# GNN kernel: chunk means held in PSUM, the feature product split into thirds, and warm-up matmuls on the tensor engine in the second edge pass

A Trainium2 kernel in raw Bass, reviewed for correctness before it was run.

## The reference

~~~python
import numpy as np
import jax
import jax.numpy as jnp
def _softmax(x, axis=-1):
    return jax.nn.softmax(x, axis=axis)
def _gelu(x):
    return jax.nn.gelu(x, approximate=True)
def _silu(x):
    return jax.nn.silu(x)
def _sigmoid(x):
    return jax.nn.sigmoid(x)
def _layernorm(x, axis=-1, eps=1e-05):
    m = jnp.mean(x, axis=axis, keepdims=True)
    v = jnp.var(x, axis=axis, keepdims=True)
    return (x - m) / jnp.sqrt(v + eps)
def _scatter_add(tgt, idx, src, axis=0):
    return tgt.at[idx].add(src)
def _segment_sum(src, seg, n):
    return jax.ops.segment_sum(src, seg, n)
kernel_name = 'mk_gnn_resnorm_d2_gnn_r64_92fd05'
def setup_inputs(seed: int=0):
    np.random.seed(seed)
    _w = jnp.asarray
    def _rec_inputs():
        import jax
        import jax.numpy as jnp
        _gk = jax.random.key(seed)
        x = -0.000202 + 1 * jax.random.normal(jax.random.fold_in(_gk, 1), (100000, 64), jnp.float32)
        src = jax.random.randint(jax.random.fold_in(_gk, 2), (50000,), 0, 100000, jnp.int32)
        dst = jax.random.randint(jax.random.fold_in(_gk, 3), (50000,), 0, 100000, jnp.int32)
        _o = jnp.argsort(dst, stable=True)
        src = src[_o]
        dst = dst[_o]
        edge_weight = jax.random.uniform(jax.random.fold_in(_gk, 13), (50000,), jnp.float32, 0.0, 0.999999)
        return (x, src, dst, edge_weight)
    x, src, dst, edge_weight = _rec_inputs()
    def _L0_gnn_setup():
        import jax, jax.numpy as jnp
        import numpy as np
        N_NODES = 100000
        N_EDGES = 1250000
        D_FEAT = 64
        D_OUT = 64
        LEAKY_ALPHA = 0.2
        L2_EPS = 1e-12
        key = jax.random.key(seed)
        ks = jax.random.split(key, 8)
        features = jax.random.normal(ks[0], (N_NODES, D_FEAT), dtype=jnp.float32)
        src = jax.random.randint(ks[1], (N_EDGES,), 0, N_NODES, dtype=jnp.int32)
        dst = jax.random.randint(ks[2], (N_EDGES,), 0, N_NODES, dtype=jnp.int32)
        edge_weight = jax.random.uniform(ks[3], (N_EDGES,), dtype=jnp.float32)
        scale = 1.0 / np.sqrt(D_FEAT)
        W1 = jax.random.normal(ks[4], (D_FEAT, D_OUT), dtype=jnp.float32) * scale
        W2 = jax.random.normal(ks[5], (D_FEAT, D_OUT), dtype=jnp.float32) * scale
        b1 = jax.random.normal(ks[6], (1, D_OUT), dtype=jnp.float32) * scale
        b2 = jax.random.normal(ks[7], (1, D_OUT), dtype=jnp.float32) * scale
        return {'features': features, 'src': src, 'dst': dst, 'edge_weight': edge_weight, 'W1': W1, 'W2': W2, 'b1': b1, 'b2': b2}
    _L0_gnn_all = _L0_gnn_setup()
    _L0_gnn_in = {k: v for k, v in _L0_gnn_all.items() if k in ('W1', 'W2', 'b1', 'b2')}
    del _L0_gnn_all
    def _L1_gnn_setup():
        import jax, jax.numpy as jnp
        import numpy as np
        EPS_L2 = 1e-12
        def _ffn(h, W1, b1, W2, b2):
            h = jax.nn.gelu(h @ W1 + b1, approximate=False)
            h = jax.nn.gelu(h @ W2 + b2, approximate=False)
            return h
        key = jax.random.key(seed)
        ks = jax.random.split(key, 8)
        N, E, D = (50000, 15625, 64)
        x = jax.random.normal(ks[0], (N, D), dtype=jnp.float32)
        edges = jax.random.randint(ks[1], (2, E), 0, N, dtype=jnp.int32)
        edge_weights = jax.random.uniform(ks[2], (E,), dtype=jnp.float32)
        s = 1.0 / np.sqrt(D)
        W1p = jax.random.normal(ks[3], (D, D), dtype=jnp.float32) * s
        b1p = jnp.zeros((D,), jnp.float32)
        W2p = jax.random.normal(ks[4], (D, D), dtype=jnp.float32) * s
        b2p = jnp.zeros((D,), jnp.float32)
        W1u = jax.random.normal(ks[5], (2 * D, D), dtype=jnp.float32) * (1.0 / np.sqrt(2 * D))
        b1u = jnp.zeros((D,), jnp.float32)
        W2u = jax.random.normal(ks[6], (D, D), dtype=jnp.float32) * s
        b2u = jnp.zeros((D,), jnp.float32)
        return {'x': x, 'edges': edges, 'edge_weights': edge_weights, 'W1p': W1p, 'b1p': b1p, 'W2p': W2p, 'b2p': b2p, 'W1u': W1u, 'b1u': b1u, 'W2u': W2u, 'b2u': b2u}
    _L1_gnn_all = _L1_gnn_setup()
    _L1_gnn_in = {k: v for k, v in _L1_gnn_all.items() if k in ('W1p', 'b1p', 'W2p', 'b2p', 'W1u', 'b1u', 'W2u', 'b2u')}
    del _L1_gnn_all
    return {'x': x, 'src': src, 'dst': dst, 'edge_weight': edge_weight, 'L0_gnn_W1': _L0_gnn_in['W1'], 'L0_gnn_W2': _L0_gnn_in['W2'], 'L0_gnn_b1': _L0_gnn_in['b1'], 'L0_gnn_b2': _L0_gnn_in['b2'], 'L1_gnn_W1p': _L1_gnn_in['W1p'], 'L1_gnn_b1p': _L1_gnn_in['b1p'], 'L1_gnn_W2p': _L1_gnn_in['W2p'], 'L1_gnn_b2p': _L1_gnn_in['b2p'], 'L1_gnn_W1u': _L1_gnn_in['W1u'], 'L1_gnn_b1u': _L1_gnn_in['b1u'], 'L1_gnn_W2u': _L1_gnn_in['W2u'], 'L1_gnn_b2u': _L1_gnn_in['b2u']}
def reference(x, src, dst, edge_weight, L0_gnn_W1, L0_gnn_W2, L0_gnn_b1, L0_gnn_b2, L1_gnn_W1p, L1_gnn_b1p, L1_gnn_W2p, L1_gnn_b2p, L1_gnn_W1u, L1_gnn_b1u, L1_gnn_W2u, L1_gnn_b2u):
    import jax
    import jax.numpy as jnp
    def _L0_gnn_ref(features, src, dst, edge_weight, W1, W2, b1, b2):
        import jax, jax.numpy as jnp
        import numpy as np
        N_NODES = 100000
        N_EDGES = 1250000
        D_FEAT = 64
        D_OUT = 64
        LEAKY_ALPHA = 0.2
        L2_EPS = 1e-12
        messages = features[src] * edge_weight[:, None]
        aggregated = jax.ops.segment_sum(messages, dst, num_segments=N_NODES)
        act = lambda x: jax.nn.leaky_relu(x, negative_slope=LEAKY_ALPHA)
        out = act(features * aggregated @ W1 + b1) + act(aggregated @ W2 + b2)
        sq = jnp.sum(out * out, axis=1, keepdims=True)
        return out * jax.lax.rsqrt(jnp.maximum(sq, L2_EPS))
    def _L1_gnn_ref(x, edges, edge_weights, W1p, b1p, W2p, b2p, W1u, b1u, W2u, b2u):
        import jax, jax.numpy as jnp
        import numpy as np
        EPS_L2 = 1e-12
        def _ffn(h, W1, b1, W2, b2):
            h = jax.nn.gelu(h @ W1 + b1, approximate=False)
            h = jax.nn.gelu(h @ W2 + b2, approximate=False)
            return h
        num_nodes = x.shape[0]
        node_indices, neighbour_indices = (edges[0], edges[1])
        nbr = x[neighbour_indices]
        messages = _ffn(nbr, W1p, b1p, W2p, b2p) * edge_weights[:, None]
        agg = jax.ops.segment_sum(messages, node_indices, num_segments=num_nodes)
        h = jnp.concatenate([x, agg], axis=1)
        out = _ffn(h, W1u, b1u, W2u, b2u)
        sq = jnp.sum(out * out, axis=-1, keepdims=True)
        out = out * jax.lax.rsqrt(jnp.maximum(sq, EPS_L2))
        return out
    edge_index = jnp.stack([src, dst])
    x = _layernorm(x + _L0_gnn_ref(x, src, dst, edge_weight, L0_gnn_W1, L0_gnn_W2, L0_gnn_b1, L0_gnn_b2), axis=-1)
    x = _layernorm(x + _L1_gnn_ref(x, edge_index, edge_weight, L1_gnn_W1p, L1_gnn_b1p, L1_gnn_W2p, L1_gnn_b2p, L1_gnn_W1u, L1_gnn_b1u, L1_gnn_W2u, L1_gnn_b2u), axis=-1)
    return x
_drawn_inputs = setup_inputs
def setup_inputs(seed=0):
    import zlib
    import numpy as np
    out = dict(_drawn_inputs(seed))
    spreads = {'L1_gnn_b1p': (0.0, 2.0),
     'L1_gnn_b2p': (0.0, 2.0),
     'L1_gnn_b1u': (0.0, 0.444),
     'L1_gnn_b2u': (0.0, 0.316)}
    factors = {'L1_gnn_W1p': 3.472, 'L1_gnn_W2p': 3.193}
    for name, (base, spread) in spreads.items():
        noise = np.random.default_rng([zlib.crc32(name.encode()), seed]).standard_normal(out[name].shape)
        drawn = base * np.exp(spread * noise) if base else spread * noise
        out[name] = jnp.asarray(drawn.astype(out[name].dtype))
    for name, factor in factors.items():
        out[name] = (out[name] * factor).astype(out[name].dtype)
    return out
~~~

## The kernel before

This version passed the check below.

Parts that the change does not touch are left out, as marked.

~~~python
import numpy as np
import concourse.bass as bass
from concourse import mybir
from contextlib import ExitStack
F32 = mybir.dt.float32
I32 = mybir.dt.int32
ALU = mybir.AluOpType
ACT = mybir.ActivationFunctionType
AX_X = mybir.AxisListType.X
P = 128
D = 64
WT = 4
G = 8
R = WT + G
CR = P * G
GH = G // 2
M8 = D + 1
PAD = 640
ZR = 32
JOIN = 4
L2_EPS = 1e-12
LN_EPS = 1e-5
SLOPE = 0.2
RSQRT_SEED = 0x5F3759DF
# ... lines 25 to 29 left out
def gnn_kernel(nc, x, src, dst, edge_weight, w1a, w2a, b1a, b2a, w1p, b1p, w2p, b2p, w1u, b1u, w2u, b2u, out):
    N = x.shape[0]
    E = src.shape[0]
    EC = E // P
    ER = E - EC * P
    NWIN = -(-E // (WT * P))
    TILES = NWIN * WT
    FILLED = EC + (ER > 0)
    MISSING = TILES - FILLED
    assert EC < TILES and MISSING < WT
    NCH = -(-N // CR)
    TAIL = N - (NCH - 1) * CR
    TG = next(g for g in range(G, 0, -1) if TAIL % g == 0 and TAIL // g <= P)
    TP = TAIL // TG
    STEPS = max(NWIN, NCH)
    EARLY = 30 * WT
    BEFORE_SCATTER = 3
    SPAN = ((1, 2, 3, 4), tuple(b % JOIN + 1 for b in range(WT)))
    JW = sum(SPAN[1])
    table = nc.dram_tensor("table", (3 * N + PAD, D), F32, kind="Internal").ap()
    state = nc.dram_tensor("state", (2 * N + PAD, D), F32, kind="Internal").ap()
    joins = nc.dram_tensor("joins", (NWIN, JW, P, P), F32, kind="Internal").ap()
# ... lines 52 to 65 left out
    with ctx:
        def sb(name, shape, dt=F32, c=ctx):
            return c.enter_context(nc.sbuf_tensor(name, shape, dt))
        def pb(name, c, banks=1):
            return c.enter_context(nc.psum_tensor(name, [P, 512] if banks == 1 else [P, banks, 512], F32))
        def sem(name, c=ctx):
            return c.enter_context(nc.semaphore(name))
# ... lines 73 to 93 left out
            weight_loads += [(t[0:D, 0:D], w), (t[D:2 * D, D:2 * D], w)]
        weight_loads += [(wz[0:D, 0:D], w2a), (wz[D:2 * D, D:2 * D], w1a), (wu1[:, :], w1u)]
        for t, b in ((bp1, b1p), (bu1, b1u), (bu2, b2u)):
            for h in range(2):
                weight_loads.append((t[h * D:(h + 1) * D, 0:1], b.rearrange("(f o) -> f o", o=1)))
        weight_loads += [(bz[0:D, 0:1], b2a.rearrange("o f -> f o")), (bz[D:2 * D, 0:1], b1a.rearrange("o f -> f o"))]
        for g in range(WT):
            weight_loads.append((bp2[0:1, g * D:(g + 1) * D], b2p.rearrange("(o f) -> o f", o=1)))
        def first_edges():
            c = ExitStack()
            with c:
                XR, TR, MR = 4, 4, 3
                xg = sb("xg", [P, TILES, D], F32, c)
                xin = [sb(f"xin{s}", [P, G, D], F32, c) for s in range(XR)]
                rows2 = [sb(f"rows2_{s}", [P, G, 2, D], F32, c) for s in range(TR)]
                means = [sb(f"means{s}", [P, G], F32, c) for s in range(2)]
                zeros = sb("zeros", [P, ZR, D], F32, c)
                trash_i = sb("trash_i", [P, WT], I32, c)
                trash = [sb(f"trash{n}", [P, WT], F32, c) for n in range(2)]
                shift = [sb(f"shift{n}", [P, TILES], F32, c) for n in range(2)]
                before = [sb(f"before{n}", [P, TILES], F32, c) for n in range(2)]
                earlier = sb("earlier", [P, WT * P], F32, c)
                weigh = [[sb(f"weigh{n}_{s}", [P, sum(SPAN[n]) * P], F32, c) for s in range(2)] for n in range(2)]
                seen = [sb(f"seen{b}", [P, (b + 1) * P], F32, c) for b in range(WT)]
                ms = [sb(f"ms0_{s}", [P, WT, D], F32, c) for s in range(MR)]
                rowp = [[pb(f"rowp{n}_{s}", c) for s in range(2)] for n in range(2)]
                sums = [pb(f"sums0_{s}", c) for s in range(2)]
                prepared, masks, loaded, loaded2, keyed, padded, shifted = (sem(q) for q in (
                    "prepared", "masks", "loaded", "loaded2", "keyed", "padded", "shifted"))
                weights_in, zeroed, zeroed3 = sem("weights_in"), sem("zeroed"), sem("zeroed3")
                x_in = [sem(f"x_in{s}") for s in range(XR)]
                built = [sem(f"built{s}") for s in range(TR)]
                meaned, centred, copied = sem("meaned"), sem("centred"), sem("copied_x")
                joined = [sem(f"joined{s}") for s in range(2)]
                rows_up, weighed, counted = sem("rows_up0"), sem("weighed0"), sem("counted0")
                gated, indexed, indexed1 = sem("gated0"), sem("indexed0"), sem("indexed1")
                COARSE = EARLY // WT // 4 * 4
                RING = 12
                def arrival(k):
                    if k < COARSE:
                        return k // 4, 16 * WT * 4
                    pair = (k - COARSE) // 2
                    of = min(2, NWIN - COARSE - 2 * pair)
                    missing = MISSING if COARSE + 2 * pair + of == NWIN else 0
                    return COARSE // 4 + pair % RING, 16 * (WT * (2 * (pair // RING) + of) - missing)
                gathered = [sem(f"gathered0_{q}") for q in range(COARSE // 4 + RING)]
                summed, taken, scattered = sem("summed0"), sem("taken0"), sem("scattered0")
                assert NWIN >= NCH
# ... lines 142 to 153 left out
                with nc.Block(no_gpsimd_drain=True) as block:
                    @block.sync
                    def _(sp):
                        def load_x(c):
                            of, p, g = chunk(x, c)
                            wait(sp, centred, c - XR + 1)
                            wait(sp, copied, c - XR + 1)
                            sp.dma_start(xin[c % XR][0:p, 0:g, :], of.rearrange("(g p) f -> p g f", g=g)).then_inc(x_in[c % XR], 16)
                        def store_rows(c):
                            to, p, g = chunk(table_rows[:, D:3 * D], c)
                            sp.wait_ge(centred, c + 1)
                            sp.wait_ge(copied, c + 1)
                            sp.dma_start(to.rearrange("(g p) f -> p g f", g=g),
                                         rows2[c % TR][0:p, 0:g, :, :].rearrange("p g a f -> p g (a f)")).then_inc(built[c % TR], 16)
                        def clear(rows, at, p, g, done):
                            sp.dma_start(rows[at:at + p * g, :].rearrange("(p g) f -> p g f", g=g), zeros[0:p, 0:g, :]).then_inc(done, 16)
                        sp.wait_ge(prepared, 1)
                        sp.dma_start(node[0][:, 0:EC], src[0:EC * P].rearrange("(p t) -> p t", p=P)).then_inc(loaded, 16)
                        if ER:
                            sp.dma_start(node[0][0:ER, EC:EC + 1], src[EC * P:E].rearrange("(p t) -> p t", t=1)).then_inc(loaded, 16)
                        for t, s in ((node[1], dst), (ew, edge_weight)):
                            sp.dma_start(t[:, 0:EC], s[0:EC * P].rearrange("(p t) -> p t", p=P)).then_inc(loaded2, 16)
# ... lines 176 to 202 left out
                    def _(pool):
                        def gather(i):
                            pool.indirect_dma_start(out=xg[:, i, :], out_offset=None, in_=x[:, :],
                                                    in_offset=bass.IndirectOffsetOnAxis(ap=node[0][:, i:i + 1], axis=0),
                                                    ).then_inc(gathered[arrival(i // WT)[0]], 16)
                        def upto(k):
                            return min(EARLY + (TILES - EARLY) * k // (NWIN - 3), FILLED)
                        def scatter(k):
# ... lines 211 to 213 left out
                            for i in range(k * WT, min((k + 1) * WT, FILLED)):
                                b = i % WT
                                pool.indirect_dma_start(out=table[:, :], out_offset=bass.IndirectOffsetOnAxis(ap=sidx[0][:, i:i + 1], axis=0),
                                                        in_=ms[k % MR][:, b, :], in_offset=None, compute_op=ALU.add,
                                                        ).then_inc(scattered, 16)
                        pool.memset(ident[:, :], 0.0).then_inc(masks, 1)
                        pool.memset(earlier[:, :], 1.0).then_inc(masks, 1)
                        pool.wait_ge(masks, 2)
# ... lines 222 to 226 left out
                        pool.iota(trash_i[:, :], pattern=[[P, WT]], base=0, channel_multiplier=1).then_inc(masks, 1)
                        pool.wait_ge(loaded, 16 * (1 + (ER > 0)))
                        for i in range(EARLY):
                            gather(i)
# ... lines 231 to 237 left out
                    def _(pe):
# ... lines 239 to 247 left out
                        def join(k):
                            pe.wait_ge(weighed, turn[0, k] + 1)
                            q, landed = arrival(k)
                            pe.wait_ge(gathered[q], landed)
                            wait(pe, taken, k - 1)
                            for a in range(WT):
# ... lines 254 to 265 left out
                    def _(act):
                        def copy_x(c0):
                            act.wait_ge(x_in[c0 % XR], 16 * (c0 // XR + 1))
                            wait(act, built[c0 % TR], 16 * (c0 // TR))
                            act.activation(rows2[c0 % TR][:, :, 0, :], xin[c0 % XR][:, :, :], ACT.Copy).then_inc(copied, 1)
                        def take(k):
                            act.wait_ge(summed, k + 1)
# ... lines 273 to 281 left out
                                store_join(k)
                                continue
                            if k >= 1:
                                take(k - 1)
                            if k < NCH:
                                copy_x(k)
                        take(NWIN - 1)
                        for s in range(2):
                            act.wait_ge(joined[s], 16 * lies(NWIN, s, 2))
                    @block.vector
                    def _(dve):
                        def build(c0):
                            s = c0 % TR
                            dve.wait_ge(x_in[c0 % XR], 16 * (c0 // XR + 1))
                            wait(dve, centred, c0 - 1)
                            dve.tensor_reduce(means[c0 % 2][:, :], xin[c0 % XR][:, :, :], AX_X, ALU.add).then_inc(meaned, 1)
                            wait(dve, built[s], 16 * (c0 // TR))
                            dve.wait_ge(meaned, c0 + 1)
                            dve.scalar_tensor_tensor(
                                out=rows2[s][:, :, 1, :], in0=means[c0 % 2][:, :].rearrange("p (g o) -> p g o", o=1).to_broadcast([P, G, D]),
                                scalar=-1.0 / D, in1=xin[c0 % XR][:, :, :], op0=ALU.mult, op1=ALU.add).then_inc(centred, 1)
                        def equal_rows(n, k):
                            q = turn[n, k]
                            dve.wait_ge(rows_up, q + 1)
                            if n == 0:
                                wait(dve, summed, k - 1)
                            else:
                                wait(dve, joined[k % 2], 16 * (k // 2))
                            for b in range(WT):
                                i, m = k * WT + b, SPAN[n][b]
                                last = dve.tensor_scalar(block_of(n, k, b), rowp[n][k % 2][:, (b + 1 - m) * P:(b + 1) * P],
                                                         key[n][:, i:i + 1], ew[:, i:i + 1], ALU.is_equal, ALU.mult)
                            last.then_inc(weighed, 1)
                            wait(dve, counted, q)
                            for b in range(WT):
# ... lines 317 to 322 left out
                        def scatter_rows(k):
                            at = slice(k * WT, (k + 1) * WT)
                            dve.wait_ge(counted, turn[0, k] + 1)
                            dve.scalar_tensor_tensor(out=shift[0][:, at], in0=before[0][:, at], scalar=0.0, in1=shift[0][:, at],
                                                     op0=ALU.is_equal, op1=ALU.mult).then_inc(gated, 1)
                            dve.wait_ge(gated, k + 1)
                            dve.tensor_tensor(sidx[0][:, at], shift[0][:, at], trash[0][:, :], ALU.add).then_inc(indexed, 1)
                        def per_tile(t):
                            return t[:, :].rearrange("p (k b) -> p k b", b=WT)
# ... lines 332 to 344 left out
                        dve.tensor_scalar(trash[0][:, :], trash_i[:, :], 3.0 * N + 1, None, ALU.add)
                        dve.tensor_scalar(trash[1][:, :], trash_i[:, :], 2.0 * N + 2, None, ALU.add).then_inc(keyed, 1)
                        dve.wait_ge(prepared, 3)
                        for h in range(2):
# ... lines 349 to 352 left out
                            dve.memset(cenz[r, D:M8], D ** -0.5)
                        dve.wait_ge(loaded, 16 * (1 + (ER > 0)))
                        dve.wait_ge(loaded2, 32 * (1 + (ER > 0)))
                        dve.wait_ge(keyed, 2)
# ... lines 357 to 376 left out
                        dve.scalar_tensor_tensor(out=shift[1][:, :], in0=before[1][:, :], scalar=0.0, in1=shift[1][:, :],
                                                 op0=ALU.is_equal, op1=ALU.mult).then_inc(indexed1, 1)
                        dve.wait_ge(indexed1, 1)
                        dve.tensor_tensor(per_tile(sidx[1]), per_tile(shift[1]),
                                          trash[1][:, :].rearrange("p (o b) -> p o b", o=1).to_broadcast([P, NWIN, WT]),
                                          ALU.add).then_inc(indexed1, 1)
        def second_edges():
            c = ExitStack()
            with c:
                SB, SY, SW, SM = 6, 4, 3, 3
                LEAD = SB + 2
# ... lines 388 to 410 left out
                HALVES = WT // JOIN
# ... lines 412 to 419 left out
                ROUNDS = NWIN + 6
                SPARE = R // 2 * M8
# ... lines 422 to 427 left out
                with nc.Block(no_gpsimd_drain=True) as block:
                    @block.sync
                    def _(sp):
                        def load(i):
                            s = i % SB
                            wait(sp, added, i - SB + 1)
                            rows, p, g = chunk(table_rows, i)
                            sp.dma_start(box[s][0:p, WT:WT + g, :, :].rearrange("p g a f -> p g (a f)"),
                                         rows.rearrange("(g p) f -> p g f", g=g)).then_inc(loaded[s], 16)
                        def load_join(i):
                            wait(sp, summed, i - SW + 1)
# ... lines 439 to 454 left out
                    def _(pool):
                        def gather(at):
                            i, b = divmod(at, WT)
                            if b == 0:
                                wait(pool, added, i - SB + 1)
                            pool.indirect_dma_start(out=box[i % SB][:, b, :, :].rearrange("p a f -> p (a f)"), out_offset=None,
                                                    in_=table_rows[:, :],
                                                    in_offset=bass.IndirectOffsetOnAxis(ap=node[1][:, at:at + 1], axis=0),
                                                    ).then_inc(gathered[i % SB], 16)
                        def upto(k):
                            return min(LEAD * WT + (FILLED - LEAD * WT) * k // (NWIN - 7), FILLED)
                        def scatter(k, h):
# ... lines 467 to 471 left out
                            for b in range(JOIN * h, JOIN * (h + 1)):
# ... lines 473 to 475 left out
                                pool.indirect_dma_start(out=state[:, :], out_offset=bass.IndirectOffsetOnAxis(ap=sidx[1][:, at:at + 1], axis=0),
                                                        in_=ms[k % SM][:, b, :], in_offset=None, compute_op=ALU.add,
                                                        engine_sem=begun if b == 0 else None).then_inc(scattered[h], 16)
                        for at in range(LEAD * WT):
                            gather(at)
                        for k in range(NWIN):
                            for h in range(HALVES):
                                scatter(k, h)
                            for at in range(upto(k), upto(k + 1)):
                                gather(at)
                        for h in range(HALVES):
                            pool.wait_ge(scattered[h], 16 * (JOIN * NWIN - (MISSING if h == HALVES - 1 else 0)))
                    @block.tensor
                    def _(pe):
                        def turn(i, q):
                            n = 3 * i + q
                            wait(pe, turned_in, n - 1)
                            if q == 0:
                                pe.wait_ge(multiplied, i + 1)
                            for g in range(4):
                                last = pe.transpose(turned_p[n % 2][:, g * P:(g + 1) * P],
                                                    box[i % SB][:, 4 * q + g, 0:2, :].rearrange("p a f -> p (a f)"), ident[:, :])
                            last.then_inc(turned, 1)
                        def products(i, q):
                            n = 3 * i + q
                            pe.wait_ge(turned_in, n + 1)
                            wait(pe, leaked, n - 1)
                            pe.matmul(z_p[n % 2][:, :], wz[:, :], turned_s[q][:, :], start=True, stop=True).then_inc(z_up, 1)
                        def outputs(i, b):
                            if b == 0:
                                pe.wait_ge(leaked, 3 * i + 3)
                                wait(pe, added, i)
                                wait(pe, squared, i)
                            for g in range(R // 2):
                                r = b * (R // 2) + g
                                last = pe.matmul(o_p[:, b, g * M8:(g + 1) * M8], leaky[i % 2][r // 4][:, r % 4 * P:(r % 4 + 1) * P],
                                                 cenz[:, :], start=True, stop=True)
                            last.then_inc(o_up, 1)
                        def turn_neighbours(i):
# ... lines 515 to 520 left out
                        def first_product(i):
                            pe.wait_ge(nt_in, i + 1)
                            wait(pe, gelu1, i)
                            pe.matmul(ffn[:, 2 * P:4 * P], wp1[:, :], nt_s[:, :], start=True, stop=True).then_inc(mixed, 1)
                        def second_product(i):
                            pe.wait_ge(gelu1, i + 1)
                            wait(pe, gelu2, i)
                            pe.matmul(ffo[:, 0:WT * D], ones[:, :], bp2[:, :], start=True, stop=False)
                            for q in range(2):
                                last = pe.matmul(ffo[:, q * P:(q + 1) * P], g1[:, q * P:(q + 1) * P], wp2[:, :],
                                                 start=False, stop=q == 1)
                            last.then_inc(mixed2, 1)
                        def join(i):
                            pe.wait_ge(joined[i % SW], 16 * (i // SW + 1))
                            pe.wait_ge(gelu2, i + 1)
                            wait(pe, taken, i)
                            for a in range(WT):
                                until = a // JOIN * JOIN + JOIN
                                for b in range(a, until):
                                    at = sum(SPAN[1][0:b]) + a % JOIN
                                    last = pe.matmul(ffo[:, (WT + a) * D:(WT + a + 1) * D], weigh[i % SW][:, at * P:(at + 1) * P],
                                                     g2[i % 2][:, b * D:(b + 1) * D], start=b == a, stop=b == until - 1)
                            last.then_inc(summed, 1)
                        def of(t, lag, what, *more):
                            if 0 <= t - lag < NWIN:
                                what(t - lag, *more)
                        for t in range(ROUNDS):
                            of(t, 2, products, 2)
                            of(t, 5, join)
                            of(t, 4, turn_neighbours)
                            of(t, 2, outputs, 0)
                            of(t, 2, outputs, 1)
                            of(t, 4, first_product)
                            of(t, 1, turn, 0)
                            of(t, 1, turn, 1)
                            of(t, 1, products, 0)
                            of(t, 1, turn, 2)
                            of(t, 1, products, 1)
                            of(t, 4, second_product)
                    @block.scalar
                    def _(act):
                        def evict(i, q):
                            act.wait_ge(turned, 3 * i + q + 1)
                            wait(act, z_up, 3 * (i - 1) + q + 1)
                            act.activation(turned_s[q][:, :], turned_p[(3 * i + q) % 2][:, :], ACT.Copy).then_inc(turned_in, 1)
                        def slope(i, q):
                            act.wait_ge(z_up, 3 * i + q + 1)
                            wait(act, o_up, 2 * (i - 1))
                            act.activation(leaky[i % 2][q][:, :], z_p[(3 * i + q) % 2][:, :], ACT.Identity, bias=bz2[:, 0:1], scale=SLOPE
                                           ).then_inc(sloped, 1)
                        def square(i):
                            act.wait_ge(o_up, 2 * (i + 1))
                            wait(act, summed_o, i)
                            act.activation(halves(sq_o[:, :, :]), banks(o_p, M8), ACT.Square).then_inc(squared, 1)
# ... lines 575 to 586 left out
                        def second_gelu(i):
                            act.wait_ge(mixed2, i + 1)
                            wait(act, summed, i - 1)
                            act.activation(g2[i % 2][:, :], ffo[:, 0:WT * D], ACT.Gelu).then_inc(gelu2, 1)
                        def take(i):
                            act.wait_ge(summed, i + 1)
# ... lines 593 to 596 left out
                        def of(t, lag, what, *more):
                            if 0 <= t - lag < NWIN:
                                what(t - lag, *more)
                        act.activation(g1[:, 0:1], ident[:, 0:1], ACT.Gelu).then_inc(preset, 1)
                        act.wait_ge(preset, 1)
                        for t in range(ROUNDS):
# ... lines 603 to 607 left out
                            of(t, 2, square)
                            of(t, 1, evict, 0)
                            of(t, 4, first_gelu)
                            of(t, 1, evict, 1)
                            of(t, 1, slope, 0)
                            of(t, 1, evict, 2)
                            of(t, 1, slope, 1)
                    @block.vector
                    def _(dve):
                        links = 0
                        def link(ins):
                            nonlocal links
                            links += 1
                            ins.then_inc(chain, 1)
                            dve.wait_ge(chain, links)
                        def multiply(i):
                            s = i % SB
                            dve.wait_ge(gathered[s], 16 * (WT * (i // SB + 1) - (MISSING if i == NWIN - 1 else 0)))
                            dve.wait_ge(loaded[s], 16 * (i // SB + 1))
                            dve.tensor_tensor(box[s][:, :, 1, :], box[s][:, :, 1, :], box[s][:, :, 0, :], ALU.mult).then_inc(multiplied, 1)
                        def leak(i, q):
                            n = 3 * i + q
                            if q == 2:
                                wait(dve, begun, i - 4)
                            dve.wait_ge(sloped, n + 1)
                            dve.scalar_tensor_tensor(out=leaky[i % 2][q][:, :], in0=z_p[n % 2][:, :], scalar=bz[:, 0:1],
                                                     in1=leaky[i % 2][q][:, :], op0=ALU.add, op1=ALU.max).then_inc(leaked, 1)
                        def sum_centred(i):
                            dve.wait_ge(squared_y, i + 1)
                            dve.tensor_reduce(v2[(i + 1) % 2][:, 1, :], sq_y[:, :, :], AX_X, ALU.add).then_inc(summed_y, 1)
                        def sum_outputs(i):
                            dve.wait_ge(squared, i + 1)
                            dve.tensor_reduce(v2[i % 2][:, 0, :], sq_o[:, :, :], AX_X, ALU.add).then_inc(summed_o, 1)
                        def roots(t):
                            at = slice(0 if t - 2 < NWIN else 1, 2 if t >= 3 else 1)
                            v, r = v2[t % 2], root[t % 2]
                            if t >= 3:
                                dve.wait_ge(summed_y, t - 2)
                                dve.tensor_scalar(v[:, 1, :], v[:, 1, :], LN_EPS, None, ALU.add).then_inc(guarded, 1)
                            if t - 2 < NWIN:
                                dve.wait_ge(summed_o, t - 1)
# ... lines 649 to 657 left out
                            if t >= 3:
                                dve.tensor_scalar(o_p[:, 0, SPARE:SPARE + R], root[t % 2][:, 1, :], 1.0, None, ALU.mult).then_inc(spread, 1)
                        def scale(i):
                            dve.tensor_tensor(banks(o_p, D), banks(o_p, D), halves(wide(root[i % 2][:, 0, :])), ALU.mult
                                              ).then_inc(scaled, 1)
                        def add_rows(i):
# ... lines 664 to 666 left out
                            dve.wait_ge(scaled, i + 1)
                            dve.tensor_tensor(halves(y[s][:, :, :]), banks(o_p, D), halves(box[i % SB][:, :, 2, :]), ALU.add).then_inc(added, 1)
                        def normalize(i):
                            s = i % SY
                            dve.wait_ge(spread, i + 1)
                            dve.tensor_tensor(y[s][:, :, :], y[s][:, :, :], wide(o_p[:, 0, SPARE:SPARE + R]), ALU.mult).then_inc(normed, 1)
                        def of(t, lag, what, *more):
                            if 0 <= t - lag < NWIN:
                                what(t - lag, *more)
                        for t in range(ROUNDS):
                            of(t, 2, sum_outputs)
                            if 2 <= t < NWIN + 3:
                                roots(t)
                            of(t, 1, leak, 0)
                            of(t, 3, normalize)
                            of(t, 2, scale)
                            of(t, 1, leak, 1)
                            of(t, 2, add_rows)
                            of(t, 1, leak, 2)
                            of(t, 0, multiply)
                            of(t, 2, sum_centred)
        def last_rows():
            c = ExitStack()
            with c:
                SP_, SY, SV = 8, 8, 4
                pair = [sb(f"pair{s}", [P, G, 2, D], F32, c) for s in range(SP_)]
                y = [sb(f"y2_{s}", [P, G, D], F32, c) for s in range(SY)]
                small = {q: [sb(f"{q}2_{s}", [P, G], F32, c) for s in range(SV)] for q in ("ssq", "inv", "var", "rstd")}
                mhalf = sb("mhalf", [P, G], F32, c)
                sq_o = [sb(f"sq_o2_{s}", [P, G, M8], F32, c) for s in range(2)]
                sq_y = [sb(f"sq_y2_{s}", [P, G, D], F32, c) for s in range(2)]
                turned_s = [[sb(f"turned_s2_{s}_{h}", [P, GH * P], F32, c) for h in range(2)] for s in range(2)]
                hid_s = [sb(f"hid_s{s}", [P, GH * P], F32, c) for s in range(2)]
                out_s = [sb(f"out_s{s}", [P, GH * P], F32, c) for s in range(2)]
                turned_p = [pb(f"turned_p2_{h}", c) for h in range(2)]
                hid_p = pb("hid_p", c)
                out_p = pb("out_p", c)
                cen_p = [pb(f"cen_p{s}", c, 2) for s in range(2)]
                loaded = [sem(f"loaded2_{s}") for s in range(SP_)]
# ... lines 706 to 721 left out
                with nc.Block(no_gpsimd_drain=True) as block:
                    @block.sync
                    def _(sp):
                        def load(i):
# ... lines 726 to 728 left out
                            sp.dma_start(pair[s][0:p, 0:g, :, :].rearrange("p g a f -> p g (a f)"),
                                         rows.rearrange("(p g) a f -> p g (a f)", g=g)).then_inc(loaded[s], 16)
                        def store(i):
                            sp.wait_ge(normed, i + 1)
# ... lines 733 to 757 left out
                    def _(pe):
                        def turn(i, h):
                            pe.wait_ge(loaded[i % SP_], 16 * (i // SP_ + 1))
                            wait(pe, turned_in[h], i)
                            for g in range(GH):
# ... lines 763 to 771 left out
                        def output(i):
                            pe.wait_ge(hid_in, i + 1)
                            wait(pe, out_in, i)
                            pe.matmul(out_p[:, :], wu2[:, :], hid_s[i % 2][:, :], start=True, stop=True).then_inc(out_up, 1)
                        def centre(i):
                            pe.wait_ge(out_in, i + 1)
# ... lines 778 to 791 left out
                    def _(act):
# ... lines 793 to 809 left out
                        def evict(i, h):
                            act.wait_ge(turned[h], i + 1)
                            wait(act, hid_up[h], i - 1)
                            act.activation(turned_s[i % 2][h][:, :], turned_p[h][:, :], ACT.Copy).then_inc(turned_in[h], 1)
                        act.activation(hid_s[0][:, 0:1], ident[:, 0:1], ACT.Gelu).then_inc(preset, 1)
                        act.wait_ge(preset, 1)
                        for t in range(NCH + 6):
# ... lines 817 to 823 left out
                    def _(dve):
                        def sum_outputs(i):
                            dve.wait_ge(squared, i + 1)
                            wait(dve, inv_in, i - SV + 1)
                            dve.tensor_reduce(small["ssq"][i % SV][:, :], sq_o[i % 2][:, :, :], AX_X, ALU.add).then_inc(summed_o, 1)
                        def guard_outputs(i):
                            ssq = small["ssq"][i % SV]
                            dve.wait_ge(summed_o, i + 1)
                            dve.tensor_scalar(ssq[:, :], ssq[:, :], L2_EPS, None, ALU.max).then_inc(guarded_o, 1)
                        def scale(i):
# ... lines 834 to 837 left out
                            dve.tensor_tensor(halves(y[s][:, :, :]), banks(cen_p[i % 2], D), halves(wide(small["inv"][i % SV])),
                                              ALU.mult).then_inc(scaled, 1)
                        def add_rows(i):
                            s = i % SY
                            dve.wait_ge(scaled, i + 1)
                            dve.wait_ge(loaded[i % SP_], 16 * (i // SP_ + 1))
                            dve.wait_ge(turned[1], i + 1)
                            dve.tensor_tensor(y[s][:, :, :], y[s][:, :, :], pair[i % SP_][:, :, 0, :], ALU.add).then_inc(added, 1)
                        def sum_centred(i):
                            dve.wait_ge(squared_y, i + 1)
                            wait(dve, rstd_in, i - SV + 1)
                            dve.tensor_reduce(small["var"][i % SV][:, :], sq_y[i % 2][:, :, :], AX_X, ALU.add).then_inc(summed_y, 1)
                        def guard_variance(i):
                            var = small["var"][i % SV]
                            dve.wait_ge(summed_y, i + 1)
                            dve.tensor_scalar(var[:, :], var[:, :], LN_EPS, None, ALU.add).then_inc(guarded_y, 1)
                        def normalize(i):
                            s = i % SY
                            dve.wait_ge(rstd_in, i + 1)
                            dve.wait_ge(squared_y, i + 1)
                            dve.tensor_tensor(y[s][:, :, :], y[s][:, :, :], wide(small["rstd"][i % SV]), ALU.mult).then_inc(normed, 1)
                        for t in range(NCH + 8):
                            of(t, 6, sum_centred)
# ... lines 861 to 869 left out
_INS = ['x', 'src', 'dst', 'edge_weight', 'L0_gnn_W1', 'L0_gnn_W2', 'L0_gnn_b1', 'L0_gnn_b2', 'L1_gnn_W1p', 'L1_gnn_b1p',
        'L1_gnn_W2p', 'L1_gnn_b2p', 'L1_gnn_W1u', 'L1_gnn_b1u', 'L1_gnn_W2u', 'L1_gnn_b2u']
def kernel(**inputs):
# ... lines 873 to 878 left out
    for name in _INS:
        a = _np.ascontiguousarray(inputs[name])
        arrays[f"in_{name}"] = a
        args.append(nc.dram_tensor(f"in_{name}", a.shape, _mybir.dt.from_np(a.dtype), kind="ExternalInput").ap())
    args.append(nc.dram_tensor("out_0", arrays["in_x"].shape, _mybir.dt.float32, kind="ExternalOutput").ap())
# ... lines 884 to 887 left out
~~~

## The change

The change shortens the critical path of the first two passes. The row sums for centring move from SBUF to a spare PSUM bank, so the centring instruction takes only one of its inputs from SBUF. In the second pass the product of features and aggregates is issued in three parts of four tiles, so that each group of transposes starts once its own part is ready. Harmless identity matmuls keep the tensor engine busy before the loop and in its early rounds, so that its clock is already up when the real work arrives.

~~~diff
--- before.py
+++ after.py
@@ -105,9 +105,8 @@
                 XR, TR, MR = 4, 4, 3
                 xg = sb("xg", [P, TILES, D], F32, c)
                 xin = [sb(f"xin{s}", [P, G, D], F32, c) for s in range(XR)]
                 rows2 = [sb(f"rows2_{s}", [P, G, 2, D], F32, c) for s in range(TR)]
-                means = [sb(f"means{s}", [P, G], F32, c) for s in range(2)]
                 zeros = sb("zeros", [P, ZR, D], F32, c)
                 trash_i = sb("trash_i", [P, WT], I32, c)
                 trash = [sb(f"trash{n}", [P, WT], F32, c) for n in range(2)]
                 shift = [sb(f"shift{n}", [P, TILES], F32, c) for n in range(2)]
@@ -117,8 +116,10 @@
                 seen = [sb(f"seen{b}", [P, (b + 1) * P], F32, c) for b in range(WT)]
                 ms = [sb(f"ms0_{s}", [P, WT, D], F32, c) for s in range(MR)]
                 rowp = [[pb(f"rowp{n}_{s}", c) for s in range(2)] for n in range(2)]
                 sums = [pb(f"sums0_{s}", c) for s in range(2)]
+                means_p = pb("means_p", c)
+                means = [means_p[:, s * G:(s + 1) * G] for s in range(2)]
                 prepared, masks, loaded, loaded2, keyed, padded, shifted = (sem(q) for q in (
                     "prepared", "masks", "loaded", "loaded2", "keyed", "padded", "shifted"))
                 weights_in, zeroed, zeroed3 = sem("weights_in"), sem("zeroed"), sem("zeroed3")
                 x_in = [sem(f"x_in{s}") for s in range(XR)]
@@ -293,13 +294,13 @@
                         def build(c0):
                             s = c0 % TR
                             dve.wait_ge(x_in[c0 % XR], 16 * (c0 // XR + 1))
                             wait(dve, centred, c0 - 1)
-                            dve.tensor_reduce(means[c0 % 2][:, :], xin[c0 % XR][:, :, :], AX_X, ALU.add).then_inc(meaned, 1)
+                            dve.tensor_reduce(means[c0 % 2], xin[c0 % XR][:, :, :], AX_X, ALU.add).then_inc(meaned, 1)
                             wait(dve, built[s], 16 * (c0 // TR))
                             dve.wait_ge(meaned, c0 + 1)
                             dve.scalar_tensor_tensor(
-                                out=rows2[s][:, :, 1, :], in0=means[c0 % 2][:, :].rearrange("p (g o) -> p g o", o=1).to_broadcast([P, G, D]),
+                                out=rows2[s][:, :, 1, :], in0=means[c0 % 2].rearrange("p (g o) -> p g o", o=1).to_broadcast([P, G, D]),
                                 scalar=-1.0 / D, in1=xin[c0 % XR][:, :, :], op0=ALU.mult, op1=ALU.add).then_inc(centred, 1)
                         def equal_rows(n, k):
                             q = turn[n, k]
                             dve.wait_ge(rows_up, q + 1)
@@ -489,10 +490,9 @@
                     def _(pe):
                         def turn(i, q):
                             n = 3 * i + q
                             wait(pe, turned_in, n - 1)
-                            if q == 0:
-                                pe.wait_ge(multiplied, i + 1)
+                            pe.wait_ge(multiplied, n + 1)
                             for g in range(4):
                                 last = pe.transpose(turned_p[n % 2][:, g * P:(g + 1) * P],
                                                     box[i % SB][:, 4 * q + g, 0:2, :].rearrange("p a f -> p (a f)"), ident[:, :])
                             last.then_inc(turned, 1)
@@ -540,11 +540,16 @@
                                     at = sum(SPAN[1][0:b]) + a % JOIN
                                     last = pe.matmul(ffo[:, (WT + a) * D:(WT + a + 1) * D], weigh[i % SW][:, at * P:(at + 1) * P],
                                                      g2[i % 2][:, b * D:(b + 1) * D], start=b == a, stop=b == until - 1)
                             last.then_inc(summed, 1)
+                        def idle_work(n):
+                            for _ in range(n):
+                                pe.matmul(ffo[:, 0:P], ident[:, :], ident[:, :], start=True, stop=True)
                         def of(t, lag, what, *more):
                             if 0 <= t - lag < NWIN:
                                 what(t - lag, *more)
+                        pe.wait_ge(gathered[0], 16)
+                        idle_work(9)
                         for t in range(ROUNDS):
                             of(t, 2, products, 2)
                             of(t, 5, join)
                             of(t, 4, turn_neighbours)
@@ -555,8 +560,10 @@
                             of(t, 1, turn, 1)
                             of(t, 1, products, 0)
                             of(t, 1, turn, 2)
                             of(t, 1, products, 1)
+                            if 2 <= t <= 3:
+                                idle_work(8)
                             of(t, 4, second_product)
                     @block.scalar
                     def _(act):
                         def evict(i, q):
@@ -619,13 +626,14 @@
                             nonlocal links
                             links += 1
                             ins.then_inc(chain, 1)
                             dve.wait_ge(chain, links)
-                        def multiply(i):
-                            s = i % SB
-                            dve.wait_ge(gathered[s], 16 * (WT * (i // SB + 1) - (MISSING if i == NWIN - 1 else 0)))
-                            dve.wait_ge(loaded[s], 16 * (i // SB + 1))
-                            dve.tensor_tensor(box[s][:, :, 1, :], box[s][:, :, 1, :], box[s][:, :, 0, :], ALU.mult).then_inc(multiplied, 1)
+                        def multiply(i, q):
+                            s, of_q = i % SB, slice(4 * q, 4 * q + 4)
+                            if q == 0:
+                                dve.wait_ge(gathered[s], 16 * (WT * (i // SB + 1) - (MISSING if i == NWIN - 1 else 0)))
+                                dve.wait_ge(loaded[s], 16 * (i // SB + 1))
+                            dve.tensor_tensor(box[s][:, of_q, 1, :], box[s][:, of_q, 1, :], box[s][:, of_q, 0, :], ALU.mult).then_inc(multiplied, 1)
                         def leak(i, q):
                             n = 3 * i + q
                             if q == 2:
                                 wait(dve, begun, i - 4)
@@ -682,9 +690,10 @@
                             of(t, 2, scale)
                             of(t, 1, leak, 1)
                             of(t, 2, add_rows)
                             of(t, 1, leak, 2)
-                            of(t, 0, multiply)
+                            for q in range(3):
+                                of(t, 0, multiply, q)
                             of(t, 2, sum_centred)
         def last_rows():
             c = ExitStack()
             with c:
~~~

## The check

The check is the build for the chip, then a run in the instruction-level simulator with its race detector on. The run must end, and the outputs must be finite and agree with the reference within bounds. The ways it can end:

A. it passes
B. a data race: two accesses to the same memory (SBUF, PSUM or DRAM) that nothing orders, a PSUM bank conflict among them
C. a semaphore race: a wait that different increments can meet, or an increment or clear that is not ordered with a wait and can change what the wait sees
D. deadlock or hang: instructions wait on each other for ever, whether the build finds the cycle, the simulator stops, or the run times out
E. NaN or inf turns up in an output or on the way
F. wrong values: finite, but they differ from the reference by more than the check allows
G. a read of memory that was never written or still holds another tile's data, or an access out of bounds
H. the build refuses the kernel: no space, an operand or instruction that the hardware rules do not allow, or a check of the builder such as low-precision accumulation
I. the chip stops the program with an error

## The review, before the run

With E = 50000 and N = 100000, `NWIN` is 98, `NCH` is 98, `MISSING` is 1 and R is 12.

**Means in PSUM.**
- `rowp` takes four banks and `sums` two, so `means_p` is the seventh of eight. The second pass already fills eight banks of its own, so no outer PSUM tensor should be in the way.
- The slots are columns 0:8 and 8:16, fp32 and aligned. Only VectorE touches the bank, so no second engine can collide there.
- `build(c0)` writes slot `c0 % 2` after `wait(dve, centred, c0 - 1)`, so the reader of two chunks ago is done. The read follows `dve.wait_ge(meaned, c0 + 1)`.
- `scalar_tensor_tensor` has one PSUM input and one SBUF input, which is allowed. The list entries are already access patterns, so dropping `[:, :]` before `rearrange` is consistent. The arithmetic is unchanged.

**Split product.**
- Slices 0:4, 4:8 and 8:12 cover R = 12 exactly. `multiplied` now rises three per window, and `turn(i, q)` waits for `n + 1 = 3i + q + 1`, which is the matching part.
- The increments come from one in-order engine, and the final count is 294.
- The q = 0 part waits for `gathered[s]` and `loaded[s]`; parts 1 and 2 follow on the same engine.
- A box slot is refilled only after `added`, which lies downstream of all three transposes. VectorE still does window i in round i and PE turns it in round i + 1, so no new cycle arises.

**Idle matmuls: data.**
- `idle_work` writes `ffo[:, 0:P]`, before the loop and in rounds 2 and 3. The first real writer of `ffo` is `second_product(0)` in round 4, on the same engine.
- ScalarE reads that half only after `mixed2`, and the other half only after `summed`. No reader or other engine overlaps the idle writes.
- `second_product` opens with `start=True`, so no identity value survives. `ident` was built in the first pass and is initialised. Shapes are 128 by 128, within one bank.

**Idle matmuls: the semaphore.**
This place deserves the least trust: `pe.wait_ge(gathered[0], 16)`.
- `gathered[0]` is raised by `.then_inc(gathered[i % SB], 16)`. For window 0 that is four separate indirect DMAs, b = 0 to 3, issued back to back by Pool with no wait between them. Together they contribute 64.
- The threshold of 16 is one DMA's worth. It can be met by any of the four, or by a mixture of their per-engine increments.
- The Trainium skill's page "DMA: Bandwidth & Descriptors" says that each of a DMA's engines posts its own +1. It also says that DMAs sharing a semaphore in flight can fill each other's count, and that one queue does not order completions.
- No data hangs on this wait, because the following matmuls read only `ident`. The ambiguity is in the semaphore itself: increments from gathers 1 to 3 are not ordered with the wait.
- The visible older DMA waits avoid this. `multiply` waits for all `16 * WT` of a slot. The first pass's `arrival` waits for complete groups of four windows or complete pairs. Loads have one semaphore per slot. This is the one visible wait on a partial count of several DMAs in flight.
- The doubt is whether the detector objects to such a wait when nothing depends on it, or treats gathers of one queue as finishing in order.
- It cannot hang: gather 0 is Pool's first gather and does not depend on PE.

**Other classes.** Nothing new reads unwritten memory, values do not change, and no operand looks illegal.

Chances: A 0.33, B 0.04, C 0.56, D 0.01, E 0.01, F 0.01, G 0.01, H 0.02, I 0.01.

Forecast: C

## The result

The version failed with a semaphore race.

~~~text
SemaphoreRace: PE (I-12818) waits for semaphore $151 gathered1_0 >= 16, which can be met by Pool (I-10183) (incremented it to 16) and also by Pool (I-10192) (incremented it to 64): on hardware the wait may pass after either.
~~~

## The repair

A later version passed the same check. Against the failing version:

~~~diff
--- before.py
+++ after.py
@@ -541,19 +541,19 @@
                                     last = pe.matmul(ffo[:, (WT + a) * D:(WT + a + 1) * D], weigh[i % SW][:, at * P:(at + 1) * P],
                                                      g2[i % 2][:, b * D:(b + 1) * D], start=b == a, stop=b == until - 1)
                             last.then_inc(summed, 1)
                         def idle_work(n):
                             for _ in range(n):
                                 pe.matmul(ffo[:, 0:P], ident[:, :], ident[:, :], start=True, stop=True)
                         def of(t, lag, what, *more):
                             if 0 <= t - lag < NWIN:
                                 what(t - lag, *more)
-                        pe.wait_ge(gathered[0], 16)
+                        pe.wait_ge(loaded[0], 16)
                         idle_work(9)
                         for t in range(ROUNDS):
                             of(t, 2, products, 2)
                             of(t, 5, join)
                             of(t, 4, turn_neighbours)
                             of(t, 2, outputs, 0)
                             of(t, 2, outputs, 1)
                             of(t, 4, first_product)
                             of(t, 1, turn, 0)
~~~

## Why

The fault is one line on the tensor engine, ahead of the second pass's round loop: `pe.wait_ge(gathered[0], 16)`.

`gathered[0]` is not raised by one DMA. Pool runs `for at in range(LEAD * WT): gather(at)`, and `i, b = divmod(at, WT)` sends at = 0, 1, 2 and 3 all to window 0. Each ends in `.then_inc(gathered[i % SB], 16)`, so the count goes 16, 32, 48, 64. Pool waits for nothing between these four gathers. The one wait in `gather`, `wait(pool, added, i - SB + 1)`, stands before the gather of b = 0. For window 0 it asks for a count of -5, which is never a real wait. All four can therefore be in flight while the tensor engine waits for 16.

The message says this with the same numbers. The wait `gathered1_0 >= 16` "can be met by Pool (I-10183) (incremented it to 16) and also by Pool (I-10192) (incremented it to 64)". In steps of 16, those two values belong to the first and the fourth gather.

The code also shows why the count cannot pass 64 here. The next DMA on that semaphore is a gather of window 6, which waits for `added` to reach 1. `added` for window 0 follows from matmuls that stand after this wait in the tensor engine's own order, so those gathers cannot come early.

`multiply(0, 0)` uses the same semaphore without trouble, because it asks for `16 * WT` = 64. All four gathers must then have finished, and nothing else can have added to the count.

The repair replaces the line with `pe.wait_ge(loaded[0], 16)`. In the second pass `load(i)` issues a single `sp.dma_start` per window with `.then_inc(loaded[s], 16)`. Only `load(0)` can bring `loaded[0]` to 16. The next DMA on it, `load(6)`, waits for `added` to reach 1, which again lies behind this wait. One DMA, one count and one meaning for the wait: this cures the ambiguity and does not merely hide it. The start of the warm-up now follows the first row load instead of the first 16 increments from the gathers, which changes timing only.

The rest of the change has no part in the failure. The means in PSUM, the three-part `multiply` with `pe.wait_ge(multiplied, n + 1)`, `idle_work` itself and its call in rounds 2 and 3 all stay in the version that passed.

Waiting for `16 * WT` on `gathered[0]` should also leave only one way to meet the wait, at the price of a later start; this was not run. The evidence does not show what either start point does to run time. The body of the `wait` helper is among the lines left out, and its use with a count below 1 is taken to be no wait.

## On a chip

The code shows no wrong result on a chip. Between the wait and the round loop stand only matmuls that read `ident` and write `ffo[:, 0:P]`, and the transposes of `turn`, which read the gathered rows, wait for `multiplied`, which for window 0 itself needs the full 64. The ambiguity is real, since the Trainium skill's page "DMA: Bandwidth & Descriptors" says DMAs in flight on one semaphore can fill each other's count, but here it would only shift when the warm-up starts.

## The review in hindsight

The review named the cause and chose the right letter. The deciding step was to count the increments behind the new wait: "For window 0 that is four separate indirect DMAs, b = 0 to 3, issued back to back by Pool with no wait between them. Together they contribute 64." Setting 64 against a threshold of 16 gives the two values in the tool's message.

Comparing with the other waits also helped: `multiply` asks for all `16 * WT` of a slot. It kept the harmlessness of the data apart from the ambiguity of the semaphore, and did not let the first excuse the second. Its open doubt, whether the detector would object when no data depends on the wait, is settled by the run: it does.

One step was left unsaid. The review did not show why window 6, which shares `gathered[0]`, cannot add to the count as well. The line `wait(pool, added, i - SB + 1)` gives that, and the same reasoning is what makes `loaded[0]` a sound replacement.

## What to carry to other kernels

When a change adds a wait on an existing DMA semaphore, list every DMA that can raise it before that wait must have passed. When all of those DMAs can be in flight together, the threshold should equal the sum of all their increments; a smaller number can then be met in several ways. The check reported such a wait even though no data hung on it. For a mere "something has arrived" signal, choose a semaphore that a single DMA raises in that span.
